# A change to a kernel

A Trainium2 kernel in raw Bass. Each change is traced through the code before it is run; then its result is given, and at the end why.

## The inputs

From the reference program:

~~~python
kernel_name = 'mk_gnn_preln_d4_gnn_r16_1c521f'
~~~

The reference program's inputs, by name, type and shape:

~~~text
x: float32 [3125, 256]
src: int32 [103125]
dst: int32 [103125]
edge_attr_18: float32 [103125, 18]
edge_attr_64: float32 [103125, 64]
edge_type_8: int32 [103125]
edge_weight: float32 [103125]
L0_gnn_Wqkv: float32 [256, 512]
L0_gnn_bqkv: float32 [512]
L0_gnn_Wk_rpe: float32 [18, 128]
L0_gnn_bk_rpe: float32 [128]
L0_gnn_Wq_rpe: float32 [18, 128]
L0_gnn_bq_rpe: float32 [128]
L1_gnn_Wq: float32 [256, 256]
L1_gnn_bq: float32 [256]
L1_gnn_Wk: float32 [256, 256]
L1_gnn_bk: float32 [256]
L1_gnn_Wv: float32 [256, 256]
L1_gnn_bv: float32 [256]
L1_gnn_We: float32 [64, 32]
L1_gnn_be: float32 [32]
L1_gnn_Wo: float32 [256, 256]
L1_gnn_bo: float32 [256]
L1_gnn_ln1_g: float32 [256]
L1_gnn_ln1_b: float32 [256]
L1_gnn_ln2_g: float32 [256]
L1_gnn_ln2_b: float32 [256]
L1_gnn_W1: float32 [256, 1024]
L1_gnn_b1: float32 [1024]
L1_gnn_W2: float32 [1024, 256]
L1_gnn_b2: float32 [256]
L1_gnn_alpha: float32 [1]
L1_gnn_beta: float32 [1]
L2_gnn_weight: float32 [8, 256, 256]
L2_gnn_gamma: float32 [256]
L2_gnn_beta: float32 [256]
L3_gnn_W: float32 [256, 256]
L3_gnn_attn_l: float32 [4, 64]
L3_gnn_attn_r: float32 [4, 64]
L3_gnn_bias: float32 [256]
~~~

## The kernel

This version passes the check below. Parts that the changes do not touch are left out, as marked.

~~~python
from contextlib import ExitStack, contextmanager
import concourse.bass as bass
from concourse import mybir
F32 = mybir.dt.float32
BF16 = mybir.dt.bfloat16
I32 = mybir.dt.int32
ALU = mybir.AluOpType
ACT = mybir.ActivationFunctionType
AX_X = mybir.AxisListType.X
P = 128
N, DIM, E = 3125, 256, 103125
BN = P - 2
NB = -(-N // BN)
NR = NB * BN
LAST = N - (NB - 1) * BN
G = 8
DUOS = G // 2
TI = 808
ISTEPS = TI // G
# ... lines 20 to 22 left out
PAIRS = G // 2
# ... lines 24 to 34 left out
GROUP = 5
# ... lines 36 to 55 left out
            def sbuf(name, shape, dt=F32):
                return ctx.enter_context(nc.sbuf_tensor(f"{label}_{name}", shape, dt))
# ... lines 58 to 68 left out
def bc(ap, n):
    return ap.unsqueeze(len(ap.shape)).to_broadcast([*ap.shape, n])
# ... lines 71 to 74 left out
def build_constants(nc, C):
    with phase(nc, "const") as ph:
        pool_step = ph.sem("pool_step")
        with ph.block() as block:
            @block.gpsimd
            def _(pool):
                n = [0]
                def link(ins):
                    n[0] += 1
                    ins.then_inc(pool_step, 1)
                    pool.wait_ge(pool_step, n[0])
                for ident in (C.ident, C.ident_b):
                    link(pool.memset(ident[:], 0.0))
                    link(pool.affine_select(out=ident[:], in_=ident[:], compare_op=ALU.not_equal, fill=1.0,
# ... lines 89 to 99 left out
                link(pool.memset(C.zeros_b[:], 0.0))
# ... lines 101 to 105 left out
                for i in range(2):
                    link(pool.memset(C.columns[:, 1, BN + i:BN + i + 1], float(BN + 1 - i)))
# ... lines 108 to 115 left out
class EdgeKeys:
    def __init__(self, order, key, other):
        self.order, self.key, self.other = order, key, other
def sort_all(nc, C, A, x, by_src, by_dst, projected, kv0, q0):
# ... lines 120 to 126 stand in the diff
    FA = A["edge_attr_64"].shape[1]
    HALF = G // 2
    KV = kv0.shape[1]
    QW = q0.shape[2]
# ... lines 131 to 135 left out
    def opening(j, b, n):
        return isinstance(j, int) and j * ROUND + b < n
# ... lines 138 to 142 left out
    def fill_blank(eng, order):
        eng.dma_start(order.rec[0:EP].rearrange("(s p c) w -> p s (c w)", p=P, c=G),
                      order.blank[:].rearrange("p c w -> p (c w)").unsqueeze(1).to_broadcast([P, STEPS, G * order.width])
                      ).then_inc(order.blanked, 16)
    def rows_main(dram):
        return dram[0:MAIN * P, :].rearrange("(p j) a -> p j a", j=MAIN)
    def rows_rest(dram):
        return dram[MAIN * P:MAIN * P + RCOL * P, :].rearrange("(g p) a -> p g a", p=P)
    with phase(nc, "sort") as ph:
# ... lines 152 to 162 stand in the diff
            K.seg_prev, K.seg_head = ph.sbuf(f"{name}_prev", [P, TB]), ph.sbuf(f"{name}_head", [P, TB])
        hot_hi = ph.sbuf("hot_hi", [P, 2, HALF, P, 2], BF16)
        hot_lo = ph.sbuf("hot_lo", [P, 2, HALF, P, 2], BF16)
        hot_hi_t = ph.sbuf("hot_hi_t", [P, 2, G, P])
        hist = ph.sbuf("hist", [NB, P])
        cum = ph.sbuf("cum", [NB, P])
        full_i = ph.sbuf("full_i", [NB, 2], I32)
# ... lines 170 to 172 left out
        duo_i = ph.sbuf("duo_i", [NB, T // 2], I32)
        duo_f = ph.sbuf("duo_f", [NB, T // 2])
        behind = ph.sbuf("behind", [NB, T // 2])
        duo_at = ph.sbuf("duo_at", [1, T // 2])
# ... lines 177 to 191 stand in the diff
        round_lo = ph.sbuf("round_lo", [P, 2, ROUND, HALF, P, 2], BF16)
        iota_twice = ph.sbuf("iota_twice", [P, P, 2], BF16)
        feat = ph.sbuf("feat", [P, ROUND, G, FA])
        feat_t = ph.sbuf("feat_t", [P, 2, HALF, P])
# ... lines 196 to 216 left out
        def link(dve, ins):
            made[0] += 1
            ins.then_inc(dve_step, 1)
            dve.wait_ge(dve_step, made[0])
        with ph.block() as block:
            @block.gpsimd
            def _(pool):
# ... lines 224 to 226 left out
                pool.memset(keys_of[0].rec[:], 0.0).then_inc(filled, 1)
                pool.memset(keys_of[1].rec[:], 0.0).then_inc(filled, 1)
                pool.iota(duo_i[:], pattern=[[DUO, T // 2]], base=0, channel_multiplier=0).then_inc(filled, 1)
                pool.memset(table[:], 0.0).then_inc(filled, 1)
                pool.memset(hot_hi_t[:], 0.0).then_inc(filled, 1)
                pool.memset(hot_hi[:], 0.0).then_inc(filled, 1)
                for K in keys_of:
# ... lines 234 to 239 left out
            def _(sp):
                for k, (tile, dram) in enumerate(loads):
# ... lines 242 to 248 left out
                sp.wait_ge(filled, len(loads) + 1)
                for c in range(2):
                    sp.dma_start(duo_w[c * FA:c * FA + FA, c * H:c * H + H], A["L1_gnn_We"]).then_inc(duo_in, 16)
# ... lines 252 to 258 stand in the diff
                    dve.wait_ge(loaded[i], 16 * PARTS)
                    link(dve, dve.tensor_scalar(lo_i[:], K.key[:], 4162.0, None, ALU.mult))
                    link(dve, dve.tensor_scalar(hi_i[:], lo_i[:], 19, None, ALU.arith_shift_right))
                    link(dve, dve.scalar_tensor_tensor(out=lo_i[:], in0=hi_i[:], scalar=-float(BN), in1=K.key[:], op0=ALU.mult, op1=ALU.add))
# ... lines 263 to 268 stand in the diff
        feat_in = [ph.sem(f"feat_in{b}") for b in range(ROUND)]
        feat_last = ph.sem("feat_last")
        feat_turned = ph.sem("feat_turned")
        feat_taken = ph.sem("feat_taken")
# ... lines 273 to 277 left out
        def position_ones(dve, K, hi_out, lo_out, cols, ready):
            for out, digit, size in ((hi_out, K.hi_b, NB), (lo_out, K.lo_b, P)):
                dve.tensor_tensor(out, iota_twice[:, 0:size, :].unsqueeze(1).to_broadcast([P, HALF, size, 2]),
                                  digit[:, cols].rearrange("p (m i) -> p m i", i=2).unsqueeze(2).to_broadcast([P, HALF, size, 2]),
                                  ALU.is_equal).then_inc(ready, 1)
        def lay_out(dve, O, counts, done):
# ... lines 284 to 286 left out
            link(dve, dve.tensor_scalar(full_i[:, 0:1], cum[:, P - 1:P], float(DUO - 1), None, ALU.add))
            link(dve, dve.tensor_scalar(full_i[:, 1:2], full_i[:, 0:1], 8, None, ALU.arith_shift_right))
            dve.tensor_scalar(room[:], full_i[:, 1:2], float(DUO), None, ALU.mult).then_inc(starts_ready, 1)
# ... lines 290 to 298 left out
            link(dve, dve.tensor_scalar(duo_at[:], ps[0:1, 3, 0:T // 2], float(NB - 1), None, ALU.min))
            duo = duo_at[:].rearrange("o (s m) -> o m s", m=PAIRS)
# ... lines 301 to 303 left out
        def lay_out_sums(pe, done):
# ... lines 305 to 307 left out
            pe.transpose(ps[:, 2, 0:NB], hist[:], C.ident[0:NB, 0:NB]).then_inc(sums, 1)
            pe.matmul(ps[0:1, 3, 0:T // 2], C.ones[0:NB, 0:1], behind[:], start=True, stop=True).then_inc(sums, 1)
        with ph.block() as block:
# ... lines 311 to 316 left out
            def _(dve):
# ... lines 318 to 320 left out
                link(dve, dve.scalar_tensor_tensor(out=rel_i[:], in0=src_i[:], scalar=8.0, in1=type_i[:], op0=ALU.mult, op1=ALU.add))
                one = by_src.words["one"]
                dve.memset(keys_of[0].rec[:, :, :, one:one + 1], 1.0)
                def ones(j, r, b):
                    cols = bass.ds(j * (2 * ROUND * G) + (r * ROUND + b) * G, G)
                    position_ones(dve, keys_of[0], round_hi[:, r, b], round_lo[:, r, b], cols, hist_ready)
# ... lines 327 to 340 left out
            def _(sp):
                full = (NB - 1) * BN
                sp.wait_ge(x_cleared, 2)
                sp.dma_start(x[0:BN, 0:NB - 1, :], A["x"][0:full].rearrange("(b p) w -> p b w", p=BN)).then_inc(x_in, 16)
                sp.dma_start(x[0:LAST, NB - 1, :], A["x"][full:N]).then_inc(x_in, 16)
                sp.dma_start(qkv_w[:], A["L0_gnn_Wqkv"].rearrange("(k p) n -> p k n", p=P)).then_inc(weights_in, 16)
                sp.dma_start(qkv_b[:], A["L0_gnn_bqkv"].rearrange("(o n) -> o n", o=1).to_broadcast([P, QW + KV])).then_inc(weights_in, 16)
            @block.tensor
            def _(pe):
                pe.matmul(ps[0:NB, 0, 0:P], C.zeros_b[:, 0:NB], C.zeros_b[:], start=True, stop=False,
                          skip_group_check=True)
                def count(ready, r, steps_in):
                    pe.wait_ge(hist_ready, ready)
                    for b in range(steps_in):
                        for c in range(G):
                            last = pe.matmul(ps[0:NB, 0, 0:P], round_hi[:, r, b, c // 2, :, c % 2], round_lo[:, r, b, c // 2, :, c % 2],
                                             start=False, stop=False, skip_group_check=True)
# ... lines 358 to 363 left out
                pe.matmul(ps[0:NB, 0, 0:P], C.zeros_b[:, 0:NB], C.zeros_b[:], start=False, stop=True,
                          skip_group_check=True).then_inc(sums, 1)
                lay_out_sums(pe, 0)
        def scatter(K, attr_dram, words, beside):
            O, A_, rec = K.order, K.order.attrs, K.rec
            reci = rec[:].bitcast(I32)
            name = O.label
            hot_ready = ph.sem(f"{name}_hot_ready")
            seg_ready = ph.sem(f"{name}_seg_ready")
# ... lines 373 to 378 left out
            table_ready = ph.sem(f"{name}_table_ready")
            looked_up = ph.sem(f"{name}_looked_up")
            row_used = [ph.sem(f"{name}_row_used{b}") for b in range(2)]
            table_moved = ph.sem(f"{name}_table_moved")
            pos_ready = ph.sem(f"{name}_pos_ready")
            scattered = [ph.sem(f"{name}_scattered{b}") for b in range(ROUND)]
# ... lines 385 to 390 stand in the diff
                    def body(j, b, ahead, tail):
                        if tail:
                            sp.wait_ge(scattered[b], j * P)
                            sp.dma_start(rec[:, b, 0:RCOL, 0:A_], rows_rest(attr_dram)).then_inc(attrs_in[0], 16)
                            sp.dma_start(rec[0:RLAST, b, RCOL, 0:A_], attr_dram[E - RLAST:E, :]).then_inc(attrs_in[0], 16)
                        elif b % 2 == 0:
# ... lines 397 to 406 left out
                def _(pool):
                    pool.wait_ge(O.blanked, 16)
                    def body(j, b, ahead, tail):
                        pool.wait_ge(words_ready, at(j, b)(1, 1))
                        pool.wait_ge(attrs_in[b // 2], j * 16 + (32 if tail else 16))
                        for d in range(PAIRS):
                            pool.wait_ge(pos_ready, at(j, b)(PAIRS, d + 1))
# ... lines 414 to 419 left out
                        pool.wait_ge(scattered[b], (ROUNDS + (b == 0)) * P)
                @block.scalar
                def _(act):
                    act.copy(table[0:NB, 0, :], starts[:]).then_inc(table_ready, 1)
# ... lines 424 to 432 stand in the diff
                                 ).then_inc(turned_copied, 1)
                    def record_words(j, b):
                        cols = bass.ds(at(j, b)(G, 0), G)
                        act.wait_ge(scattered[b], j * P)
                        act.sem_inc(words_begun, 1)
                        for w, src, whole in words:
                            last = act.copy((reci if whole else rec)[:, b, :, O.words[w]], src[:, cols])
                        last.then_inc(words_ready, 1)
                    keys(0, 0)
                    turn(0, 0, 0)
                    turn(0, 0, 1)
                    record_words(0, 0)
                    def body(j, b, ahead, tail):
# ... lines 446 to 453 stand in the diff
                                keys(*ahead)
                            if ahead and d in (1, 2):
                                turn(*ahead, d - 1)
                            beside.scalar(act, j, b, d, tail)
# ... lines 458 to 462 left out
                def _(dve):
                    def one_hots(j, b):
                        position_ones(dve, K, hot_hi[:, b % 2, :, 0:NB, :], hot_lo[:, b % 2], bass.ds(at(j, b)(G, 0), G), hot_ready)
# ... lines 466 to 474 left out
                    def body(j, b, ahead, tail):
                        n, u = at(j, b), b % 2
                        for h in range(2):
                            dve.wait_ge(keys_ready, n(2, h + 1))
                            for c in range(4 * h, 4 * h + 4):
                                first, mates = (0, P) if c % 2 else (1, 0)
                                end = P * (c % 4) + P
                                last = dve.scalar_tensor_tensor(out=junk[:, c, 0:P + mates].rearrange("p (t e) -> p t e", e=P),
                                                                in0=ps[:, 4 + h, end - P - mates:end].rearrange("p (t e) -> p t e", e=P),
                                                                scalar=key_cur[:, u, c:c + 1], in1=earlier[:, first:2, :],
                                                                op0=ALU.is_equal, op1=ALU.mult, accum_out=rank[:, u, c:c + 1])
                            last.then_inc(ranked, 1)
                            for c in range(4 * h, 4 * h + 4):
                                dve.wait_ge(looked_up, n(G, c + 1))
                                dve.scalar_tensor_tensor(out=junk[:, c, 2 * P:3 * P], in0=ps[:, 2 + c % 2, 0:P], scalar=1.0,
                                                         in1=hot_lo[:, u, c // 2, :, c % 2], op0=ALU.mult, op1=ALU.mult,
# ... lines 491 to 494 left out
                                    one_hots(*ahead)
                        beside.vector(dve, j, b, tail)
                    steps(dve, body)
                    beside.vector_end(dve)
# ... lines 499 to 506 stand in the diff
                        if not opening(j, b, 1) or h:
                            pe.wait_ge(turned_copied, at(j, b)(2, h))
                        for c in range(4):
                            last = pe.matmul(ps[:, 0, P * c:P * c + P], hot_hi[:, b % 2, 2 * h + c // 2, :, c % 2], C.ident_b[:],
                                             start=True, stop=True)
                        last.then_inc(turned, 1)
                    def keys(j, b, h, first=False):
                        pe.wait_ge(seg_ready, at(j, b)(1, 1))
# ... lines 515 to 525 stand in the diff
                    def body(j, b, ahead, tail):
                        n, u = at(j, b), b % 2
# ... lines 528 to 542 stand in the diff
                            if ahead and d in (2, 3):
                                keys(*ahead, d - 2)
                            beside.tensor(pe, j, b, d, tail)
                    steps(pe, body)
                    pe.wait_ge(table_ready, PAIRS * ISTEPS + 1)
# ... lines 548 to 550 left out
        class FirstPass:
            @staticmethod
            def sync(sp, j, b, tail):
                if not opening(j, b, ROUND):
# ... lines 555 to 564 left out
            def vector(dve, j, b, tail):
                u = b % 2
                if not opening(j, b, 2):
                    dve.wait_ge(next_used, at(j, b)(1, 0) - 1)
                position_ones(dve, keys_of[1], next_hi[:, u], next_lo[:, u], bass.ds(at(j, b)(G, 0), G), next_ready)
# ... lines 570 to 576 left out
            def count(pe, u, tiles):
                for c in tiles:
                    last = pe.matmul(ps[0:NB, TABLE, P:2 * P], next_hi[:, u, c // 2, :, c % 2], next_lo[:, u, c // 2, :, c % 2],
                                     start=False, stop=False, skip_group_check=True)
                return last
            @classmethod
            def tensor_count(cls, pe, j, b):
                if opening(j, b, 1):
# ... lines 585 to 588 left out
            def multiply(pe, j, b):
                pe.wait_ge(feat_taken, at(j, b)(1, 1))
                for i in range(HALF):
                    last = pe.matmul(ps[:, SPARE, 2 * H * i:2 * H * i + 2 * H], feat_t[:, b % 2, i, :], duo_w[:], start=True, stop=True)
                last.then_inc(feat_made, 1)
            @classmethod
            def tensor(cls, pe, j, b, d, tail):
                if d == 0 and not opening(j, b, 1):
                    cls.multiply(pe, *((j, b - 1) if b else (j - 1, ROUND - 1)))
                if d == 2:
# ... lines 599 to 601 left out
                    if not opening(j, b, 1):
                        pe.wait_ge(feat_staged, at(j, b)(1, 0))
                    for i in range(HALF):
                        last = pe.transpose(ps[:, SPARE, P * i:P * i + P], feat[:, b, 2 * i:2 * i + 2, :].rearrange("p c a -> p (c a)"),
                                            C.ident[:])
                    last.then_inc(feat_turned, 1)
            @classmethod
            def tensor_end(cls, pe):
# ... lines 610 to 612 left out
                pe.matmul(ps[0:NB, TABLE, P:2 * P], C.zeros_b[:, 0:NB], C.zeros_b[:], start=False, stop=True,
                          skip_group_check=True).then_inc(sums, 1)
# ... lines 615 to 618 left out
            def stage(act, j, b):
                act.wait_ge(feat_made, at(j, b)(1, 1))
                act.wait_ge(feat_stored[b % 2], turn_of(j, b) * 16)
                act.copy(feat_out[:, b % 2], ps[:, SPARE, 0:HALF * 2 * H].rearrange("p (c w) -> p c w", c=G)).then_inc(feat_staged, 1)
            @classmethod
            def scalar(cls, act, j, b, d, tail):
                last = None if opening(j, b, 1) else ((j, b - 1) if b else (j - 1, ROUND - 1))
# ... lines 626 to 631 left out
                if d == 3:
                    act.wait_ge(feat_turned, at(j, b)(1, 1))
                    act.copy(feat_t[:, b % 2], ps[:, SPARE, :].rearrange("p (i e) -> p i e", i=HALF)).then_inc(feat_taken, 1)
            @classmethod
            def scalar_end(cls, act):
# ... lines 637 to 642 left out
                for heads, far in C.far_tables:
                    lead = MOST_HEADS - heads
                    act.dma_start(far[0:FAR_ROWS].rearrange("(p c) w -> p c w", p=P),
                                  C.far_blank[:, lead:lead + DIM + 2 * heads].unsqueeze(1).to_broadcast([P, FAR_ROWS // P, DIM + 2 * heads])
# ... lines 647 to 669 left out
        class SecondPass:
            @staticmethod
            def store(sp, j):
                sp.wait_ge(qkv_staged, j * 2 + 2)
                sp.sem_inc(stores_begun, 1)
                sp.dma_start(kv0[bass.ds(j * BN, BN), :], kv_row[0:BN, :]).then_inc(kv_stored, 16)
# ... lines 676 to 684 left out
            def vector(dve, j, b, tail):
# ... lines 686 to 701 left out
                if b == 3:
# ... lines 703 to 706 left out
                    dve.tensor_tensor(kv_row[:], ps[:, SPARE, QW:QW + KV], qkv_b[:, QW:QW + KV], ALU.add).then_inc(qkv_staged, 1)
# ... lines 708 to 738 left out
            def scalar(act, j, b, d, tail):
# ... lines 740 to 748 left out
                if b == 2 and d == 1:
                    act.wait_ge(cur_turned, j + 1)
                    act.copy(cur_t[:], ps[:, SPARE, 0:2 * P].rearrange("p (k e) -> p k e", k=2)).then_inc(cur_copied, 1)
# ... lines 752 to 796 left out
    C = Consts()
    C.psum = ctx.enter_context(nc.psum_tensor("banks", [P, 8, 512], F32))
    C.ident, C.ident_b = sb("ident", [P, P]), sb("ident_b", [P, P], BF16)
    C.lower, C.upper = sb("lower", [P, P]), sb("upper", [P, P])
    C.ones, C.to_next = sb("ones", [P, P]), sb("to_next", [P, P])
    C.zeros_b = sb("zeros_b", [P, P], BF16)
    C.iota, C.iota_i, C.iota_b = sb("iota", [P, P]), sb("iota_i", [P, P], I32), sb("iota_b", [P, P], BF16)
    C.columns, C.minus_p = sb("columns", [P, 2, P]), sb("minus_p", [P, 1])
    C.far_blank = sb("far_blank", [P, DIM + 2 * MOST_HEADS])
    C.far_blanked = nc.alloc_semaphore("far_blanked")
# ... lines 807 to 821 left out
def edge_layer(nc, C, L, label, tab, q, acc, weights):
    kind, H, O, koff = L.kind, L.heads, L.order, L.koff
    MW, OW, ps = L.msg_width, L.out_width, C.psum
# ... lines 825 to 829 left out
    QW = L.q_width
# ... lines 831 to 870 left out
    with phase(nc, label) as ph:
# ... lines 872 to 878 left out
        lo_b = ph.sbuf("lo_b", [P, G], BF16)
# ... lines 880 to 934 left out
        with ph.block() as block:
            @block.sync
            def _(sp):
                if kind == 0:
                    sp.wait_ge(cleared, 1)
                    for c in range(G // 2):
                        for i, (w, bias) in enumerate(weights):
                            r0 = c * O.width
                            cols = slice(i * QW, i * QW + QW)
                            sp.dma_start(w_attr[r0:r0 + O.attrs, c, cols], w).then_inc(weights_in, 16)
                            r0 += O.words["one"]
                            sp.dma_start(w_attr[r0:r0 + 1, c, cols], bias.rearrange("(o n) -> o n", o=1)).then_inc(weights_in, 16)
# ... lines 947 to 957 left out
            def _(pool):
                if kind == 0:
                    pool.memset(w_attr[:], 0.0).then_inc(cleared, 1)
                def body(j, b):
                    r = b % BUFS
                    pool.wait_ge(rec_in[b // LOAD], j * 16 + 16)
                    for c in range(G):
                        if c % 4 == 0:
                            if not first_steps(j, b, BUFS):
                                pool.wait_ge(summed, at(j, b)(PAIRS, c // 2 + 2) - BUFS * PAIRS)
# ... lines 968 to 973 left out
            def _(pe):
# ... lines 975 to 1007 left out
                def expand(j, b, pairs):
# ... lines 1009 to 1018 left out
                    for m in pairs:
                        bank = BANKS[(PAIRS * b + m) % 3]
                        out = ps[:, bank, :].rearrange("p (c w) -> p c w", c=2)
                        rows = q[:, bass.ds(blocks[m], 1), :].rearrange("p o w -> p (o w)")
                        if not (isinstance(j, int) and j == 0 and PAIRS * b + m < 3):
                            pe.wait_ge(edges_used, n(PAIRS, m) - 2)
# ... lines 1025 to 1034 left out
                def turn_scores(j, b):
# ... lines 1036 to 1043 left out
                    pe.transpose(ps[0:HG, 4, P:2 * P], score[:].rearrange("p g h -> p (g h)"), C.ident[:]).then_inc(score_turned, 1)
                def turn_back(j, b):
# ... lines 1046 to 1055 left out
                    pe.transpose(ps[:, 0, 2 * P + HG:2 * P + 2 * HG], last_max[:], C.ident[0:HG, 0:HG]).then_inc(exp_turned, 1)
                def sums(j, b, h):
# ... lines 1058 to 1061 left out
                    for m in (2 * h, 2 * h + 1):
                        if not (first_steps(j, b, 1) and m < 2):
                            pe.wait_ge(sums_copied, n(PAIRS, m) - 1)
# ... lines 1065 to 1069 left out
                def with_past(j, b, m):
                    n = at(j, b)
                    block = blocks_of(pe, O, j, b, UNROLL)[m]
                    if not (first_steps(j, b, 1) and m == 0):
                        pe.wait_ge(acc_kept, n(PAIRS, m))
                    pe.matmul(ps[:, 6 + m % 2, 0:OW], C.ident[0:BN, :],
                              acc[0:BN, bass.ds(block, 1), :].rearrange("p o w -> p (o w)"), start=False, stop=True).then_inc(summed, 1)
# ... lines 1077 to 1136 left out
            def _(act):
                ends_rows = C.ends[0:T, 0:OW].rearrange("(i q) w -> q i w", q=2)
                def columns(j, b):
                    act.wait_ge(rec_in[b // LOAD], j * 16 + 16)
                    act.copy(lo_b[:], rec[:, b, :, lo])
                    act.copy(seg_wide[:], rec[:, b, :, seg:seg + 1].to_broadcast([P, G, H])).then_inc(cols_ready, 1)
# ... lines 1143 to 1164 left out
                def one_hot(j, b, between=None):
# ... lines 1166 to 1172 left out
                    if not first_steps(j, b, 2):
                        act.wait_ge(summed, n(PAIRS, 0) - PAIRS)
# ... lines 1175 to 1183 left out
                def move_sums(j, b, pairs):
# ... lines 1185 to 1188 left out
                    for m in pairs:
                        act.wait_ge(summed, n(PAIRS, m + 1))
                        if kind == 1:
                            act.copy(acc[:, bass.ds(blocks[m], 1), :].rearrange("p o w -> p (o w)"), ps[:, 6 + m % 2, 0:OW]
                                     ).then_inc(acc_kept, 1)
                            act.copy(pair_sums[ENDS:P, b % HELD, m, :], ps[ENDS:P, 6 + m % 2, 0:OW]).then_inc(sums_copied, 1)
                            continue
                        if not first_steps(j, b, 1):
                            act.wait_ge(added, n(PAIRS, m) - (PAIRS - 1))
                        act.copy(pair_sums[:, b % HELD, m, :], ps[:, 6 + m % 2, 0:OW]).then_inc(sums_copied, 1)
                    if PAIRS - 1 in pairs and (b % HELD == HELD - 1 or b == size(j) - 1):
                        held = b % HELD + 1
                        act.wait_ge(sums_copied, n(PAIRS, PAIRS))
                        act.dma_start(ends_rows[:, bass.ds(at(j, b + 1 - held)(PAIRS, 0), held * PAIRS), :],
                                      pair_sums[BN:P, 0:held].rearrange("p s m w -> p (s m) w")).then_inc(ends_out, 16)
# ... lines 1204 to 1246 left out
            def _(dve):
# ... lines 1248 to 1290 left out
                def add_sums(j, b, blocks, m):
                    n = at(j, b)
                    dve.wait_ge(sums_copied, n(PAIRS, m + 1))
                    if not (first_steps(j, b, 1) and m == 0):
                        dve.wait_ge(added, n(PAIRS, m))
                    rows = acc[:, bass.ds(blocks[m], 1), :].rearrange("p o w -> p (o w)")
                    dve.tensor_tensor(rows, pair_sums[:, b % HELD, m, :], rows, ALU.add).then_inc(added, 1)
# ... lines 1298 to 1308 left out
                def key_half(j, b, h):
# ... lines 1310 to 1315 left out
                    if kind == 0:
                        for m in (2 * h, 2 * h + 1):
                            k2 = kv[:, r, 2 * m:2 * m + 2, 0:QW]
                            dve.wait_ge(at_edges, n(PAIRS, m + 1))
# ... lines 1320 to 1325 left out
                def multiply_half(j, b, h):
                    n, r = at(j, b), b % BUFS
                    for m in (2 * h, 2 * h + 1):
                        k2 = kv[:, r, 2 * m:2 * m + 2, 0:QW]
                        dve.wait_ge(keyed, n(keyed_links, m + 1 if kind == 0 else h + 1))
                        dve.wait_ge(at_edges, n(PAIRS, m + 1))
                        by = bank_of(b, m)[:, :, QW:2 * QW] if kind == 0 else bank_of(b, m)
                        dve.tensor_tensor(k2, by, k2, ALU.mult).then_inc(edges_used, 1)
                def finish_scores(j, b, between):
# ... lines 1335 to 1345 left out
                    dve.wait_ge(edges_used, n(PAIRS, PAIRS))
# ... lines 1347 to 1401 left out
def relation_sums(nc, C, O, label, tab, acc):
# ... lines 1403 to 1405 left out
    ps = C.psum
    BUFS = BUFS2
# ... lines 1408 to 1410 left out
    IOTA = 7
# ... lines 1412 to 1415 left out
    def opening(j, b, n):
        return isinstance(j, int) and j * UNROLL + b < n
# ... lines 1418 to 1427 left out
    with phase(nc, label) as ph:
        rec = ph.sbuf("rec", [P, UNROLL, G, RW])
        reci = rec[:].bitcast(I32)
        rows = ph.sbuf("rows", [P, BUFS, G, DIM])
# ... lines 1432 to 1439 left out
        with ph.block() as block:
# ... lines 1441 to 1466 left out
            def _(pe):
                def body(j, b, ahead):
                    n = at(j, b)
                    if not opening(j, b, SETS):
                        pe.wait_ge(added, n(PAIRS, 0) - (SETS - 1) * PAIRS)
# ... lines 1472 to 1481 left out
            def _(dve):
                dve.tensor_copy(ps[:, IOTA, 0:P], C.iota[:]).then_inc(cleared, 1)
# ... lines 1484 to 1494 left out
                def body(j, b, ahead):
# ... lines 1496 to 1505 left out
                    for m in range(PAIRS):
                        if not (opening(j, b, 1) and m == 0):
                            dve.wait_ge(added, n(PAIRS, m))
# ... lines 1509 to 1568 left out
def move_parts(act, C, L, S):
    for k in range(TB):
        act.wait_ge(S.conts_summed, k + 1)
        act.copy(S.sums[:, k, 0:L.msg_width], C.psum[:, FAR_BANKS[k % len(FAR_BANKS)], 0:L.msg_width]).then_inc(S.sums_ready, 1)
# ... lines 1573 to 1577 left out
        pool.indirect_dma_start(S.far_dram, bass.IndirectOffsetOnAxis(ap=S.row_i[:, k:k + 1], axis=0), S.sums[:, k, :], None
                                ).then_inc(S.far_out, 16)
def load_parts(sp, S):
    sp.wait_ge(S.far_out, 16 * TB)
    sp.wait_ge(S.far_cleared, 1)
    for g in range(GROUPS):
        rows = S.far_dram[GROUP * g * BN:GROUP * (g + 1) * BN, :]
        sp.dma_start(S.far[0:BN, group_of(g), :], rows.rearrange("(b p) w -> p b w", p=BN)).then_inc(S.far_in, 16)
# ... lines 1586 to 1615 left out
    def link(ins):
        made[0] += 1
        ins.then_inc(S.post_step, 1)
        dve.wait_ge(S.post_step, made[0])
# ... lines 1620 to 1622 left out
    link(dve.scalar_tensor_tensor(out=most, in0=S.dens[:, 0], scalar=DEN_EPS, in1=S.dens[:, 1], op0=ALU.add, op1=ALU.add))
# ... lines 1624 to 1627 left out
def group_join(dve, L, S, home, g, done, extra=0):
# ... lines 1629 to 1654 left out
def split_parts(nc, C, L, ph, S, beside=Alone):
    H, O, MW, OW, ps = L.heads, L.order, L.msg_width, L.out_width, C.psum
# ... lines 1657 to 1697 left out
            def link(ins):
                made[0] += 1
                ins.then_inc(S.dve_step, 1)
                dve.wait_ge(S.dve_step, made[0])
# ... lines 1702 to 1741 left out
def measure(dve, M, b, rows):
    dve.bn_stats(out=M.stats[:, b, :], in_=rows).then_inc(M.measured, 1)
# ... lines 1744 to 1747 left out
        last = dve.bn_aggr(out=M.moments[:, b, :], in_=M.stats[:, b, :])
# ... lines 1749 to 1760 left out
def join_and_project(nc, C, L, label, far_dram, home, x, tables, x_kept, h_kept, ln, weights, key_bias, q_scale, heads):
    ps, O = C.psum, L.order
# ... lines 1763 to 1765 left out
    with phase(nc, label) as ph:
        S = Parts(ph, L, far_dram)
# ... lines 1768 to 1795 left out
        class Weights:
            @staticmethod
            def sync(sp):
# ... lines 1799 to 1801 left out
                for cols, (w, vec) in zip(columns, weights):
                    sp.dma_start(weight[:, :, cols], w.rearrange("(k p) n -> p k n", p=P)).then_inc(weights_in, 16)
                    sp.dma_start(bias[:, cols], vec.rearrange("(o n) -> o n", o=1).to_broadcast([P, DIM])).then_inc(weights_in, 16)
                sp.dma_start(key_more[:], key_bias.rearrange("(o n) -> o n", o=1).to_broadcast([P, DIM // heads])).then_inc(weights_in, 16)
# ... lines 1806 to 1826 left out
            def vector(dve):
# ... lines 1828 to 1835 left out
                dve.tensor_tensor(keys, keys, key_more[:].unsqueeze(1).to_broadcast([P, heads, DIM // heads]), ALU.add).then_inc(bias_step, 1)
# ... lines 1837 to 1839 left out
        with ph.block() as block:
# ... lines 1841 to 1851 left out
            def _(sp):
                for b in range(NB):
                    sp.wait_ge(staged, b + 1)
                    sp.dma_start(tables[b * BN:b * BN + BN, :], stage[0:BN, b % 3, :]).then_inc(stored[b % 3], 16)
# ... lines 1856 to 1887 left out
            def _(act):
                def copy_turned(t, i):
# ... lines 1890 to 1895 left out
                    act.copy(hn_t[:, b % 2], ps[:, TURNED + b % 2, 0:2 * P].rearrange("p (k e) -> p k e", k=2)).then_inc(turned_copied, 1)
# ... lines 1897 to 1923 left out
            def _(dve):
# ... lines 1925 to 1936 left out
                for t in range(GROUPS + 1):
                    g = t
                    inside = g < GROUPS
                    if inside:
                        group_scales(dve, L, S, home, O.has_edges, g)
                        group_join(dve, L, S, home, g, x_added, 1)
                        rows = x[:, group_of(g), :]
                        dve.tensor_tensor(rows, rows, home[:, group_of(g), 0:DIM], ALU.add).then_inc(x_added, 1)
# ... lines 1945 to 1967 left out
def join_and_forward(nc, C, L, label, far_dram, home, x, rel, x_kept, h_kept, out_w, out_b, alpha_dram, ln, w1, b1, w2, b2, beta_dram, rel_w):
    ps, O = C.psum, L.order
# ... lines 1970 to 1978 left out
    with phase(nc, label) as ph:
        S = Parts(ph, L, far_dram)
# ... lines 1981 to 2016 left out
        class Weights(Alone):
            @staticmethod
            def sync(sp):
# ... lines 2020 to 2023 left out
                for tile, v in ((alpha, alpha_dram), (beta, beta_dram)):
                    sp.dma_start(tile[:], v.rearrange("(o n) -> o n", o=1).to_broadcast([P, 1])).then_inc(vectors_in, 16)
                for tile, v in ((bias_o, out_b), (bias2, b2)):
                    sp.dma_start(tile[:], v.rearrange("(o n) -> o n", o=1).to_broadcast([P, DIM])).then_inc(vectors_in, 16)
# ... lines 2028 to 2058 left out
        with ph.block() as block:
# ... lines 2060 to 2082 left out
            def _(sp):
# ... lines 2084 to 2086 left out
                for g in range(GROUPS):
# ... lines 2088 to 2091 left out
                    for b in members(g):
                        for c in range(CHUNKS):
                            n = CHUNKS * b + c
                            sp.wait_ge(staged, n + 1)
                            sp.dma_start(rel[b * BN:b * BN + BN, CHUNK * c:CHUNK * c + CHUNK], stage[0:BN, n % SLOTS, :]).then_inc(stored[n % SLOTS], 16)
# ... lines 2097 to 2195 left out
            def _(act):
                readers = []
                def copy_turned(multiplied, value):
# ... lines 2199 to 2202 left out
                    act.copy(turned_t[:, t % 3], ps[:, TURNED + t % 2, 0:2 * P].rearrange("p (k e) -> p k e", k=2)).then_inc(turned_copied, 1)
# ... lines 2204 to 2220 left out
                def evacuate(b):
                    for c in range(CHUNKS):
# ... lines 2223 to 2226 left out
                        act.copy(stage[:, n % SLOTS, :], ps[:, CHUNK_BANK[c], :]).then_inc(staged, 1)
# ... lines 2228 to 2295 left out
def batch_norm_and_tables(nc, C, label, agg, x, right, feat, gamma_dram, beta_dram, w_dram, att_l_dram, att_r_dram):
    ps = C.psum
# ... lines 2298 to 2301 left out
    with phase(nc, label) as ph:
# ... lines 2303 to 2346 left out
        with ph.block() as block:
# ... lines 2348 to 2357 left out
            def _(sp):
                for i, v in enumerate((gamma_dram, beta_dram)):
                    sp.dma_start(vecs[:, i, :], v.rearrange("(o n) -> o n", o=1).to_broadcast([P, DIM])).then_inc(vecs_in, 16)
# ... lines 2361 to 2364 left out
                for b in range(NB):
                    sp.wait_ge(staged, b + 1)
                    sp.dma_start(feat[b * BN:b * BN + BN, :], stage[0:BN, b % 3, 0:H + DIM]).then_inc(stored[b % 3], 16)
# ... lines 2368 to 2399 left out
            def _(act):
# ... lines 2401 to 2416 left out
                def copy_turned(b):
# ... lines 2418 to 2420 left out
                    act.copy(h_t[:, b % 2], ps[:, TURNED + b % 2, 0:2 * P].rearrange("p (k e) -> p k e", k=2)).then_inc(turned_copied, 1)
                def evacuate(b):
# ... lines 2423 to 2426 left out
                    act.copy(stage[:, b % 3, :], ps[:, PRODUCT + b % 4, 0:WIDE]).then_inc(staged, 1)
# ... lines 2428 to 2502 left out
def combine(nc, C, L, label, far_dram, home, target, bias_dram, out):
    O = L.order
    with phase(nc, label) as ph:
        S = Parts(ph, L, far_dram)
# ... lines 2507 to 2511 left out
        class Bias(Alone):
            @staticmethod
            def sync(sp):
                sp.dma_start(bias[:], bias_dram.rearrange("(o n) -> o n", o=1).to_broadcast([P, DIM])).then_inc(bias_in, 16)
            @staticmethod
            def vector(dve):
                dve.wait_ge(bias_in, 16)
                for g in range(GROUPS):
                    group = target[:, group_of(g), :]
                    dve.tensor_tensor(group, group, bias[:].unsqueeze(1).to_broadcast([P, GROUP, DIM]), ALU.add).then_inc(bias_added, 1)
        S.split_tiles(L, ph.sbuf)
        split_parts(nc, C, L, ph, S, Bias)
        with ph.block() as block:
            @block.sync
            def _(sp):
# ... lines 2527 to 2531 left out
                sp.dma_start(out[(NB - 1) * BN:N], target[0:LAST, NB - 1, :]).then_inc(stored, 16)
# ... lines 2533 to 2537 left out
            def _(dve):
                maxima(dve, L, S, home)
                dve.wait_ge(bias_added, GROUPS)
                for g in range(GROUPS):
                    group_scales(dve, L, S, home, O.has_edges, g)
                    group_join(dve, L, S, home, g, x_added, 1)
                    rows = target[:, group_of(g), :]
                    dve.tensor_tensor(rows, rows, home[:, group_of(g), 0:DIM], ALU.add).then_inc(x_added, 1)
def build(nc, A, out):
    with ExitStack() as ctx:
        C = make_constants(nc, ctx)
        by_src = make_order(nc, ctx, "by_src", 18, 24, one=18, seg=19, lo=20, idx=21)
        by_dst = make_order(nc, ctx, "by_dst", 32, 40, seg=32, lo=33, idx=34, rel=35, weight=36)
        C.orders = (by_src, by_dst)
        x = ctx.enter_context(nc.sbuf_tensor("x", [P, NB, DIM], F32))
        def table(name, rows, cols):
            return nc.dram_tensor(name, (rows, cols), F32, kind="Internal").ap()
        build_constants(nc, C)
        C.ends = table("ends", TB * P, DIM + 2 * MOST_HEADS)
        C.far_tables = [(heads, table(f"far{i}", FAR_ROWS + TB * P, DIM + 2 * heads))
                        for i, heads in enumerate((16, 8, A["L3_gnn_attn_l"].shape[0]))]
# ... lines 2559 to 2562 left out
        with nc.sbuf_tensor("acc0", [P, NB, L.out_width], F32) as acc:
# ... lines 2564 to 2573 left out
        with nc.sbuf_tensor("acc1", [P, NB, L.out_width], F32) as acc:
# ... lines 2575 to 2583 left out
        with nc.sbuf_tensor("right3", [P, NB, H3], F32) as right:
# ... lines 2585 to 2588 left out
            with nc.sbuf_tensor("acc3", [P, NB, L.out_width], F32) as acc:
# ... lines 2590 to 2612 left out
~~~

## The check

Each version is built for the chip and then run in the instruction-level simulator with its race detector on. The run must end, and the outputs must be finite and agree with the reference within bounds. A version can fail by a data race, a semaphore race, a deadlock, NaN or inf, wrong values, a read of memory that it has not written, or a refusal by the build. The simulator fills memory that was never written with NaN and refuses most reads of bytes that still belong to an earlier tile.

## Change 1, to the kernel above

~~~diff
--- before.py
+++ after.py
@@ -120,7 +120,8 @@
     ps = C.psum
     ROUND = 4
     ROUNDS = ISTEPS // ROUND
-    IOTA, SPARE, TABLE = 7, 1, 6
+    SPARE, TABLE = 1, 6
+    TABLES = 4
     PAIRS_OF_ROUNDS = ISTEPS // (2 * ROUND)
     LAST_ROUND = ISTEPS - PAIRS_OF_ROUNDS * 2 * ROUND
     H = projected.shape[1]
@@ -152,11 +153,13 @@
         src_i, dst_i, type_i = (ph.sbuf(name, [P, TI], I32) for name in ("src_i", "dst_i", "type_i"))
         weight = ph.sbuf("weight", [P, TI])
         rel_i = ph.sbuf("rel_i", [P, TI], I32)
-        hi_i = ph.sbuf("hi_i", [P, TI], I32)
+        hi_i = rel_i
         lo_i = ph.sbuf("lo_i", [P, TI], I32)
+        codes = ph.sbuf("codes", [P, 2, TI], BF16)
         keys_of = (EdgeKeys(by_src, src_i, dst_i), EdgeKeys(by_dst, dst_i, src_i))
-        for K in keys_of:
+        for i, K in enumerate(keys_of):
             name = K.order.label
+            K.code = codes[:, i, :]
             K.hi_b, K.lo_b = ph.sbuf(f"{name}_hi", [P, TI], BF16), ph.sbuf(f"{name}_lo", [P, TI], BF16)
             K.seg = ph.sbuf(f"{name}_seg", [P, TI])
             K.rec = ph.sbuf(f"{name}_rec", [P, ROUND, G, K.order.width])
@@ -177,15 +180,14 @@
         duo_hi = ph.sbuf("duo_hi", [1, STEPS])
         duo_lo = ph.sbuf("duo_lo", [1, STEPS])
         starts = ph.sbuf("starts", [NB, P])
-        table = ph.sbuf("table", [P, 2, P])
+        table = ph.sbuf("table", [P, TABLES, P])
         junk = ph.sbuf("junk", [P, G, 3 * P], BF16)
         earlier = ph.sbuf("earlier", [P, 2, P], BF16)
         base = ph.sbuf("base", [P, 2, G])
         rank = ph.sbuf("rank", [P, 2, G])
         pos_i = ph.sbuf("pos_i", [P, ROUND, G], I32)
         key_cur = ph.sbuf("key_cur", [P, 2, G])
-        halves = ph.sbuf("halves", [P, 2, G, 2], BF16)
-        ident_hi = ph.sbuf("ident_hi", [P, P], BF16)
+        code_cur = ph.sbuf("code_cur", [P, 2, G], BF16)
         next_hi = ph.sbuf("next_hi", [P, 2, HALF, NB, 2], BF16)
         next_lo = ph.sbuf("next_lo", [P, 2, HALF, P, 2], BF16)
         round_hi = ph.sbuf("round_hi", [P, 2, ROUND, HALF, NB, 2], BF16)
@@ -252,7 +254,6 @@
             @block.vector
             def _(dve):
                 dve.tensor_copy(iota_twice[:], bc(C.iota[:], 2))
-                dve.tensor_scalar(ident_hi[:], C.ident_b[:], float(BN), None, ALU.mult)
                 dve.memset(earlier[:, 0, :], 1.0)
                 dve.tensor_copy(earlier[:, 1, :], C.lower[:])
                 for i, K in enumerate(keys_of):
@@ -263,6 +264,9 @@
                     dve.tensor_copy(K.hi_b[:], hi_i[:])
                     link(dve, dve.tensor_copy(K.lo_b[:], lo_i[:]))
                     dve.tensor_scalar(K.seg[:], K.key[:], 1.0, None, ALU.add)
+                    link(dve, dve.scalar_tensor_tensor(out=lo_i[:], in0=hi_i[:], scalar=float(P), in1=lo_i[:], op0=ALU.mult, op1=ALU.add))
+                    link(dve, dve.tensor_scalar(lo_i[:], lo_i[:], float(127 * P), float(1 << 16), ALU.add, ALU.mult))
+                    link(dve, dve.tensor_copy(K.code, lo_i[:].bitcast(F32)))
         hist_ready = ph.sem("hist_ready")
         hist_used = ph.sem("hist_used")
         sums = ph.sem("sums")
@@ -385,6 +389,8 @@
             scatters_begun = ph.sem(f"{name}_scatters_begun")
             words_begun = ph.sem(f"{name}_words_begun")
             loads_begun = ph.sem(f"{name}_loads_begun")
+            def running(d):
+                return ps[:, TABLE + d % 2, 0:P]
             with ph.block() as block:
                 @block.sync
                 def _(sp):
@@ -424,9 +430,8 @@
                     beside.scalar_start(act)
                     def keys(j, b):
                         u, cols = b % 2, bass.ds(at(j, b)(G, 0), G)
-                        act.copy(key_cur[:, u, :], K.key[:, cols])
-                        act.copy(halves[:, u, :, 0], K.hi_b[:, cols])
-                        act.copy(halves[:, u, :, 1], K.lo_b[:, cols]).then_inc(seg_ready, 1)
+                        act.copy(key_cur[:, u, :], K.code[:, cols])
+                        act.copy(code_cur[:, u, :], K.code[:, cols]).then_inc(seg_ready, 1)
                     def turn(j, b, h):
                         act.wait_ge(turned, at(j, b)(2, h + 1))
                         act.copy(hot_hi_t[0:NB, b % 2, 4 * h:4 * h + 4, :], ps[0:NB, 0, :].rearrange("k (c e) -> k c e", c=4)
@@ -446,8 +451,9 @@
                         n = at(j, b)
                         for d in range(PAIRS):
                             act.wait_ge(table_moved, n(PAIRS, d + 1))
-                            act.wait_ge(looked_up, n(G, 2 * d))
-                            act.copy(table[0:NB, (d + 1) % 2, :], ps[0:NB, TABLE, 0:P]).then_inc(table_ready, 1)
+                            if not (opening(j, b, 1) and d < 3):
+                                act.wait_ge(looked_up, n(G, 2 * d) - 4)
+                            act.copy(table[0:NB, (d + 1) % TABLES, :], running(d + 1)[0:NB]).then_inc(table_ready, 1)
                             if ahead and d == 0:
                                 if not opening(j, b, 1):
                                     act.wait_ge(pos_ready, n(PAIRS, 0))
@@ -499,8 +505,9 @@
                 @block.tensor
                 def _(pe):
                     pe.matmul(ps[:, TABLE, P:2 * P], C.zeros_b[:], C.zeros_b[:], start=True, stop=False, skip_group_check=True)
-                    pe.matmul(ps[:, TABLE, 0:P], C.zeros_b[:], C.zeros_b[:], start=True, stop=False, skip_group_check=True)
-                    pe.matmul(ps[0:NB, TABLE, 0:P], C.ident[0:NB, 0:NB], starts[:], start=False, stop=False, skip_group_check=True)
+                    for d in range(2):
+                        pe.matmul(running(d), C.zeros_b[:], C.zeros_b[:], start=True, stop=False, skip_group_check=True)
+                        pe.matmul(running(d)[0:NB], C.ident[0:NB, 0:NB], starts[:], start=False, stop=False, skip_group_check=True)
                     beside.tensor_start(pe)
                     def turn(j, b, h):
                         pe.wait_ge(hot_ready, at(j, b)(2, 2))
@@ -515,11 +522,17 @@
                         if not first:
                             pe.wait_ge(ranked, at(j, b)(2, h) - 1)
                         for c in range(4):
-                            for i, rows in enumerate((ident_hi, C.ident_b)):
-                                last = pe.matmul(ps[:, 4 + h, P * c:P * c + P], halves[:, b % 2, 4 * h + c, i:i + 1].to_broadcast([P, P]),
-                                                 rows[:], start=(i == 0), stop=(i == 1))
+                            last = pe.matmul(ps[:, 4 + h, P * c:P * c + P], code_cur[:, b % 2, 4 * h + c:4 * h + c + 1].to_broadcast([P, P]),
+                                             C.ident_b[:], start=True, stop=True)
                         last.then_inc(keys_ready, 1)
+                    def move(d, pairs):
+                        for u, m in pairs:
+                            for c in (2 * m, 2 * m + 1):
+                                last = pe.matmul(running(d), hot_hi[:, u, c // 2, :, c % 2], hot_lo[:, u, c // 2, :, c % 2],
+                                                 start=False, stop=False, skip_group_check=True)
+                        last.then_inc(table_moved, 1)
                     turn(0, 0, 0)
+                    move(1, [(0, 0)])
                     turn(0, 0, 1)
                     keys(0, 0, 0, True)
                     keys(0, 0, 1, True)
@@ -528,15 +541,15 @@
                         pe.wait_ge(turned_copied, n(2, 2))
                         for d in range(PAIRS):
                             pe.wait_ge(table_ready, n(PAIRS, d + 1))
-                            if d == 0:
+                            if d == 2:
                                 beside.tensor_count(pe, j, b)
-                            for c in (2 * d, 2 * d + 1):
-                                last = pe.matmul(ps[:, TABLE, 0:P], hot_hi[:, u, c // 2, :, c % 2], hot_lo[:, u, c // 2, :, c % 2],
-                                                 start=False, stop=False, skip_group_check=True)
-                            last.then_inc(table_moved, 1)
+                            if d < PAIRS - 1:
+                                move(d, [(u, d), (u, d + 1)])
+                            elif ahead:
+                                move(d, [(u, d), (ahead[1] % 2, 0)])
                             for c in (2 * d, 2 * d + 1):
                                 pe.wait_ge(row_used[c % 2], n(4, c // 2))
-                                pe.matmul(ps[:, 2 + c % 2, 0:P], hot_hi_t[:, u, c, :], table[:, d % 2, :],
+                                pe.matmul(ps[:, 2 + c % 2, 0:P], hot_hi_t[:, u, c, :], table[:, d % TABLES, :],
                                           start=True, stop=True).then_inc(looked_up, 1)
                             if ahead and d in (1, 2):
                                 turn(*ahead, d - 1)
~~~

### Trace

1. The diff, hunk by hunk:
   - `IOTA` is dropped in `sort_all` and `TABLES = 4` is added.
   - `hi_i` becomes `rel_i`. `codes` [P, 2, TI] BF16 is new, and `K.code` is a slice of it.
   - `table` grows to 4 slots. `halves` becomes `code_cur`, and `ident_hi` goes.
   - Three linked DVE instructions build `K.code` through `lo_i`.
   - `running(d)` names columns 0:P of bank 6 or 7.
   - ACT `keys` copies the code into `key_cur` and `code_cur`.
   - ACT waits for `looked_up` four tiles less, and copies `running(d + 1)` into `table[(d + 1) % 4]`.
   - PE seeds two banks, uses one matmul per tile in `keys`, gains `move`, issues one move early, and shifts `tensor_count` to d == 2.

2. `hi_i = rel_i`. The printed write of `rel_i` as itself is in a later block (`out=rel_i[:], in0=src_i[:]`). All reads of `hi_i` are in the preparation block: the `lo_i` instruction, the `K.hi_b` copy, and the new `in0=hi_i[:]`. The `K.hi_b` copy carries no increment, but linked DVE instructions stand after it before the next pass writes `hi_i`. The lifetimes do not meet.

3. Do the code's bits survive? `lo_i = hi_i*128 + lo_i` follows the linked copy into `K.lo_b`, so the old digit has been taken. For node 3124, hi is 24 and lo is 100, giving 3172. Adding 127*128 = 16256 gives 19428, and multiplying by 65536 gives about 1.273e9, below 2^31. The Trainium skill says VectorE computes in fp32, exact for integers only below 2^24. Here the significand needs only 15 bits, so the larger product is exact too. The bits are 0x3F80 + 3172 in the upper half and zero below: a finite positive number whose bf16 copy is exact. With lo below 126, hi*128+lo is distinct per node. Both edits of `lo_i` and the `K.code` copy are linked, so pass i=1 overwrites nothing still being read. The padding keys' fill is in left-out lines; small values near the node range would still give finite distinct codes.

4. Key comparison. `code_cur[..., c]` broadcast as stationary against `C.ident_b` gives out[m, n] = code[n]. The old pair of matmuls gave 126*hi + lo there. The product is one bf16 value plus zeros, exact in fp32 PSUM. `key_cur` is F32 copied from the same `K.code`, so `is_equal` compares like with like. `seg_ready` rides on the later of ACT's two copies. PE waits for it in `keys`, and DVE's `keys_ready` wait follows PE. All of `codes` is written in the preparation block before these reads.

5. Table contents. Number pairs globally. The lookup for pair p needs starts plus the counts of pairs 0..p-1.
   - Initially both banks hold starts; `table[0]` gets starts directly.
   - `move(1, [(0, 0)])` gives bank 7 pair 0: right for pair 1.
   - d=0 adds pairs 0,1 to bank 6: right for pair 2.
   - d=1 adds 1,2 to bank 7, now 0..2: right for pair 3.
   - d=2 adds 2,3 to bank 6: right for pair 4.
   - d=3 adds 3 and the next step's pair 0 to bank 7, now 0..4: right for pair 5.
   - The next d=0 adds pairs 4,5 to bank 6: right for pair 6.

   After the early move each move advances its bank by two pairs, and each pair enters both banks once, except the last, whose d=3 move is skipped. The sums are the required ones.

6. `table_moved`. The early move makes 1. ACT at d=0 waits for 1 and copies bank 7 into slot 1. At d=1 it waits for 2, after PE's d=0 move, and copies bank 6 into slot 2. In step 50, d=2 waits for 203: one initial, 200 from fifty steps, then two from d=0 and d=1. That is the bank 7 move. In the last step (100) the d=3 move is skipped as `ahead` is empty, so the total is 1 + 400 + 3 = 404. ACT's last wait is n(4,4) = 404. `table_ready` ends at 1 + 404 = 405 = `PAIRS * ISTEPS + 1`. The counts close.

7. Can PE write a bank while ACT reads it? PE at d=0 writes bank 6 after `table_ready` 4s+1, which is ACT's bank 6 read from the previous d=3. At d=1 bank 7 follows 4s+2, ACT's bank 7 read at d=0. At d=2 and d=3 the values are 4s+3 and 4s+4, again the reads of the same bank. In the other direction ACT reads only after the move's increment on its last matmul. The Trainium skill says matmuls complete in program order, so that covers the whole move.

8. `tensor_count` writes bank 6, columns P:2P, so sharing the bank matters. At d=2 PE has already waited for 4s+3: ACT's bank 6 read at d=1 is over. ACT's next bank 6 read waits for the d=2 move, which is issued after the count. Meanwhile, of the two table banks, ACT may read bank 7 only. The collision rule, which is per bank and quadrant, is kept. The final zero matmul is in `tensor_end`, whose call is left out near the final `table_ready` wait. The seeding `start=True` in bank 6 clears its bits as in the old code; the zero data under the counts then makes overwrite and add agree.

9. Slot reuse. ACT at step s, d writes slot (d+1)%4, last read by pair 4s+d-3, whose two lookups bring `looked_up` to 8s+2d-4. The wait is `n(G, 2 * d) - 4`, exactly that. At s=0, d=3 it is 2: pair 0's lookups, whose slot 0 is overwritten. The skipped d=0..2 write fresh slots 1..3. Rows NB..P of all four slots come from `pool.memset(table[:], 0.0)`.

10. What else did the stronger `looked_up` wait protect? `hot_hi_t[b % 2]` is overwritten by `turn(*ahead, ...)` at d=1, when ACT has only looked_up 8s-2, short of step s-1's eighth tile. The line `act.wait_ge(turned, ...)` closes it: PE issues that turn in step s after every lookup of step s-1. For `code_cur` and `key_cur`, ACT still waits for `pos_ready` n(PAIRS, 0), which depends on the previous step's ranks. Step 0's buffer 1 is unused.

11. Does the d=3 move read the next step's one-hots too early? `turn(*ahead, 0)` at d=1 on the same PE has waited for `hot_ready` of that step, both digits. `ahead[1] % 2` keeps parity over rounds of four. `one_hots(*ahead)` overwrites the buffer whose last move was step s-1's d=3; the lookups issued after that move are waited on by DVE first.

12. Progress. PE's table wait at d needs ACT's copy at d-1, whose own waits are for a move from PE's d-2 and older lookups. PE's count at d=2 counts earlier one-hots; DVE's next write into that buffer comes in the next step. No cycle appears among these waits. The SBUF change is +3232-3232+1024-256-32 = +736 bytes per partition, so a space sum is skipped. Remaining uses of `IOTA`, `halves` or `ident_hi` in `sort_all` could only stand in left-out lines; no printed line of `sort_all` shows one.

13. Weighing: the riskiest new access is PE's accumulation into banks 6 and 7 beside ACT's copies. It is closed by `pe.wait_ge(table_ready, n(PAIRS, d + 1))` one way and `act.wait_ge(table_moved, n(PAIRS, d + 1))` the other. The arithmetic and slot reuse also close, so the forecast is a pass.

Verdict before the run: it passes the check (chance of passing: 85 in 100).

### Result

The version passed the check.

## Why change 1 passed

A near version failed with a data race:

~~~text
PsumBankConflict: PSUM bank conflict (core 0): PE WRITE(banks) and the earlier Activation READ(banks) both use PSUM bank 6, partitions 0-31, and nothing orders them: the earlier instruction is Activation instruction #12 and engine PE is only synchronized with Activation instructions through #8.
Prior Instruction I-1077 : ACT TensorCopy wait:S[sort_by_src_table_moved]>=1 out=[dt.float32@sort_table_set+128:[[512, 25], [1, 128]]] in=[dt.float32@banks_set+3328:[[4096, 25], [1, 128]]]  update:S[sort_by_src_table_ready]++1
[cut]
~~~

From that version to this one (the hunks that bear on the fault; 8 others are left out):

~~~diff
--- before.py
+++ after.py
@@ -386,7 +389,7 @@
             scatters_begun = ph.sem(f"{name}_scatters_begun")
             words_begun = ph.sem(f"{name}_words_begun")
+            loads_begun = ph.sem(f"{name}_loads_begun")
             def running(d):
-                return ps[:, TABLE, 2 * P * (d % 2):2 * P * (d % 2) + P]
-            loads_begun = ph.sem(f"{name}_loads_begun")
+                return ps[:, TABLE + d % 2, 0:P]
             with ph.block() as block:
                 @block.sync
~~~

The riskiest place is PE accumulating one running table while ACT copies the other. At d == 0 PE passes `pe.wait_ge(table_ready, n(PAIRS, d + 1))` with only 1 in the first step, so nothing holds its move behind ACT's copy of `running(1)`.

`return ps[:, TABLE + d % 2, 0:P]` keeps that sound: PE writes bank 6 while ACT reads bank 7. The next bank 7 write, at d == 1, waits for `table_ready` 2, which that copy raises. In general, PE's wait at each d is for ACT's last read of the same bank.

The near version returned `ps[:, TABLE, 2 * P * (d % 2):2 * P * (d % 2) + P]`, two column ranges of bank 6. Its message fits: the ACT copy waits for `table_moved` >= 1, reads banks offset 3328 = 6*512 + 256, which is `running(1)`, and writes table offset 128, slot 1. The PE write is not named; likely it is the first d == 0 move into `running(0)`. The message states the rule, same bank and partitions 0-31 unordered; the PSUM page gives it by bank and quadrant, disjoint columns included.

By that page, the second `start=True` seed in one bank would also clear the first table's bits, so its starts would be overwritten. Two banks avoid this too.

On a chip. No chip run of this version is shown, and a pass in the simulator leaves that open.

The trace in hindsight. The forecast was right. Step 7 decided it: it paired each `table_ready` value with ACT's read of the same bank, the exact order the near version lacked. Steps 5, 6 and 9 add the table sums, the counts and the four-slot reuse, and their numbers recount correctly: 404 moves, 405 table increments, and the looked-up wait of 8s+2d-4. Steps 3, 8, 10, 11 and 12 leaned partly on left-out lines: the padding keys, the `tensor_end` call, the producer of `pos_ready`, the condition around `one_hots(*ahead)`, the body of `tensor_count`, and any leftover use of removed names. The pass settles those doubts for the simulator only.

To carry over. When an accumulator is split in two so that PE can fill one half while ACT reads the other, check that the halves lie in different PSUM banks, or in different 32-partition quadrants of one bank, not merely different columns, and that each wait covers the last read of the same half.
